# Attention softmax normalisation moved behind the transposes in the GAT weight pipeline, with the node-offset constant moved to module level

A Trainium2 kernel in raw Bass, reviewed for correctness before it was run.

## The reference

~~~python
import numpy as np
import jax
import jax.numpy as jnp
def _softmax(x, axis=-1):
    return jax.nn.softmax(x, axis=axis)
def _gelu(x):
    return jax.nn.gelu(x, approximate=True)
def _silu(x):
    return jax.nn.silu(x)
def _sigmoid(x):
    return jax.nn.sigmoid(x)
def _layernorm(x, axis=-1, eps=1e-05):
    m = jnp.mean(x, axis=axis, keepdims=True)
    v = jnp.var(x, axis=axis, keepdims=True)
    return (x - m) / jnp.sqrt(v + eps)
def _scatter_add(tgt, idx, src, axis=0):
    return tgt.at[idx].add(src)
def _segment_sum(src, seg, n):
    return jax.ops.segment_sum(src, seg, n)
kernel_name = 'mk_gnn_resnorm_d4_gnn_r32_be42ed'
def setup_inputs(seed: int=0):
    np.random.seed(seed)
    _w = jnp.asarray
    def _rec_inputs():
        import jax
        import jax.numpy as jnp
        _gk = jax.random.key(seed)
        x = -0.000202 + 1 * jax.random.normal(jax.random.fold_in(_gk, 1), (50000, 128), jnp.float32)
        src = jax.random.randint(jax.random.fold_in(_gk, 2), (25000,), 0, 50000, jnp.int32)
        dst = jnp.minimum((50000 * jax.random.uniform(jax.random.fold_in(_gk, 3), (25000,)) ** 2.0).astype(jnp.int32), 49999)
        _o = jnp.argsort(dst, stable=True)
        src = src[_o]
        dst = dst[_o]
        edge_attr_128 = -5.16925e-05 + 1.00005 * jax.random.normal(jax.random.fold_in(_gk, 12), (25000, 128), jnp.float32)
        edge_type_8 = jax.random.randint(jax.random.fold_in(_gk, 14), (25000,), 0, 8, jnp.int32)
        edge_weight = -0.00126848 + 0.999356 * jax.random.normal(jax.random.fold_in(_gk, 15), (25000,), jnp.float32)
        return (x, src, dst, edge_attr_128, edge_type_8, edge_weight)
    x, src, dst, edge_attr_128, edge_type_8, edge_weight = _rec_inputs()
    def _L0_gnn_setup():
        import jax, jax.numpy as jnp
        import numpy as np
        N_NODES = 50000
        def _gin_conv(x, src, dst, wa, ba, wb, bb):
            agg = jax.ops.segment_sum(x[src], dst, num_segments=N_NODES)
            h = x + agg
            h = jnp.maximum(h @ wa + ba, 0.0)
            return h @ wb + bb
        key = jax.random.key(seed)
        ks = jax.random.split(key, 8)
        E = 15625
        d_in, d_h, d_out, d_lat = (128, 64, 256, 128)
        x = jax.random.normal(ks[0], (N_NODES, d_in), dtype=jnp.float32)
        edge_index = jax.random.randint(ks[1], (2, E), 0, N_NODES, dtype=jnp.int64)
        edge_attr = jax.random.normal(ks[2], (E,), dtype=jnp.float32)
        def glorot(k, shape):
            fan_in, fan_out = shape
            lim = (6.0 / (fan_in + fan_out)) ** 0.5
            return jax.random.uniform(k, shape, jnp.float32, -lim, lim)
        return {'x': x, 'edge_index': edge_index, 'edge_attr': edge_attr, 'w1a': glorot(ks[3], (d_in, d_h)), 'b1a': jnp.zeros((d_h,), jnp.float32), 'w1b': glorot(ks[4], (d_h, d_h)), 'b1b': jnp.zeros((d_h,), jnp.float32), 'w2a': glorot(ks[5], (d_h, d_out)), 'b2a': jnp.zeros((d_out,), jnp.float32), 'w2b': glorot(ks[6], (d_out, d_out)), 'b2b': jnp.zeros((d_out,), jnp.float32), 'wl': glorot(ks[7], (d_out, d_lat)), 'bl': jnp.zeros((d_lat,), jnp.float32)}
    _L0_gnn_all = _L0_gnn_setup()
    _L0_gnn_in = {k: v for k, v in _L0_gnn_all.items() if k in ('w1a', 'b1a', 'w1b', 'b1b', 'w2a', 'b2a', 'w2b', 'b2b', 'wl', 'bl')}
    del _L0_gnn_all
    def _L1_gnn_setup():
        import jax, jax.numpy as jnp
        import numpy as np
        N_NODES = 50000
        N_EDGES = 25000
        N_RELS = 8
        N_BASES = 4
        IN_FEAT = 128
        OUT_FEAT = 128
        key = jax.random.key(seed)
        k = jax.random.split(key, 7)
        x = jax.random.normal(k[0], (N_NODES, IN_FEAT), dtype=jnp.float32)
        edge_norm = jax.random.uniform(k[1], (N_EDGES,), dtype=jnp.float32)
        bases = jax.random.normal(k[2], (N_BASES, IN_FEAT, OUT_FEAT), dtype=jnp.float32) * 0.05
        w_comp = jax.random.normal(k[3], (N_RELS, N_BASES), dtype=jnp.float32)
        edge_src = jax.random.randint(k[4], (N_EDGES,), 0, N_NODES, dtype=jnp.int32)
        edge_dst = jax.random.randint(k[5], (N_EDGES,), 0, N_NODES, dtype=jnp.int32)
        edge_type = jax.random.randint(k[6], (N_EDGES,), 0, N_RELS, dtype=jnp.int32)
        return {'x': x, 'edge_norm': edge_norm, 'bases': bases, 'w_comp': w_comp, 'edge_src': edge_src, 'edge_dst': edge_dst, 'edge_type': edge_type}
    _L1_gnn_all = _L1_gnn_setup()
    _L1_gnn_in = {k: v for k, v in _L1_gnn_all.items() if k in ('bases', 'w_comp')}
    del _L1_gnn_all
    def _L2_gnn_setup():
        import jax, jax.numpy as jnp
        import numpy as np
        N_NODES = 10000
        N_EDGES = 20000
        D_IN = 128
        D_OUT = 128
        key = jax.random.key(seed)
        k1, k2, k3 = jax.random.split(key, 3)
        x = jax.random.normal(k1, (N_NODES, D_IN), dtype=jnp.float32)
        W = jax.random.normal(k2, (D_OUT, D_IN), dtype=jnp.float32) * (1.0 / np.sqrt(D_IN))
        bias = jnp.zeros((D_OUT,), dtype=jnp.float32)
        edge_index = jax.random.randint(k3, (2, N_EDGES), 0, N_NODES, dtype=jnp.int64)
        return {'x': x, 'W': W, 'bias': bias, 'edge_index': edge_index}
    _L2_gnn_all = _L2_gnn_setup()
    _L2_gnn_in = {k: v for k, v in _L2_gnn_all.items() if k in ('W', 'bias')}
    del _L2_gnn_all
    def _L3_gnn_setup():
        import jax, jax.numpy as jnp
        import numpy as np
        N = 50000
        E = 25000
        D = 128
        DE = 128
        L = 3
        key = jax.random.key(seed)
        ks = jax.random.split(key, 10)
        s = 0.05
        return dict(x=jax.random.normal(ks[0], (N, D), jnp.float32), edge_index=jax.random.randint(ks[1], (2, E), 0, N, jnp.int32), edge_attr=jax.random.normal(ks[2], (E, DE), jnp.float32), W=jax.random.normal(ks[3], (L, D, D), jnp.float32) * s, att_src=jax.random.normal(ks[4], (L, D), jnp.float32) * s, att_dst=jax.random.normal(ks[5], (L, D), jnp.float32) * s, W_e=jax.random.normal(ks[6], (L, DE, D), jnp.float32) * s, att_edge=jax.random.normal(ks[7], (L, D), jnp.float32) * s, bias=jnp.zeros((L, D), jnp.float32), ln_gamma=jnp.ones((L, D), jnp.float32), ln_beta=jnp.zeros((L, D), jnp.float32))
    _L3_gnn_all = _L3_gnn_setup()
    _L3_gnn_in = {k: v for k, v in _L3_gnn_all.items() if k in ('W', 'att_src', 'att_dst', 'W_e', 'att_edge', 'bias', 'ln_gamma', 'ln_beta')}
    del _L3_gnn_all
    return {'x': x, 'src': src, 'dst': dst, 'edge_attr_128': edge_attr_128, 'edge_type_8': edge_type_8, 'edge_weight': edge_weight, 'L0_gnn_w1a': _L0_gnn_in['w1a'], 'L0_gnn_b1a': _L0_gnn_in['b1a'], 'L0_gnn_w1b': _L0_gnn_in['w1b'], 'L0_gnn_b1b': _L0_gnn_in['b1b'], 'L0_gnn_w2a': _L0_gnn_in['w2a'], 'L0_gnn_b2a': _L0_gnn_in['b2a'], 'L0_gnn_w2b': _L0_gnn_in['w2b'], 'L0_gnn_b2b': _L0_gnn_in['b2b'], 'L0_gnn_wl': _L0_gnn_in['wl'], 'L0_gnn_bl': _L0_gnn_in['bl'], 'L1_gnn_bases': _L1_gnn_in['bases'], 'L1_gnn_w_comp': _L1_gnn_in['w_comp'], 'L2_gnn_W': _L2_gnn_in['W'], 'L2_gnn_bias': _L2_gnn_in['bias'], 'L3_gnn_W': _L3_gnn_in['W'], 'L3_gnn_att_src': _L3_gnn_in['att_src'], 'L3_gnn_att_dst': _L3_gnn_in['att_dst'], 'L3_gnn_W_e': _L3_gnn_in['W_e'], 'L3_gnn_att_edge': _L3_gnn_in['att_edge'], 'L3_gnn_bias': _L3_gnn_in['bias'], 'L3_gnn_ln_gamma': _L3_gnn_in['ln_gamma'], 'L3_gnn_ln_beta': _L3_gnn_in['ln_beta']}
def reference(x, src, dst, edge_attr_128, edge_type_8, edge_weight, L0_gnn_w1a, L0_gnn_b1a, L0_gnn_w1b, L0_gnn_b1b, L0_gnn_w2a, L0_gnn_b2a, L0_gnn_w2b, L0_gnn_b2b, L0_gnn_wl, L0_gnn_bl, L1_gnn_bases, L1_gnn_w_comp, L2_gnn_W, L2_gnn_bias, L3_gnn_W, L3_gnn_att_src, L3_gnn_att_dst, L3_gnn_W_e, L3_gnn_att_edge, L3_gnn_bias, L3_gnn_ln_gamma, L3_gnn_ln_beta):
    import jax
    import jax.numpy as jnp
    def _L0_gnn_ref(x, edge_index, edge_attr, w1a, b1a, w1b, b1b, w2a, b2a, w2b, b2b, wl, bl):
        import jax, jax.numpy as jnp
        import numpy as np
        N_NODES = 50000
        def _gin_conv(x, src, dst, wa, ba, wb, bb):
            agg = jax.ops.segment_sum(x[src], dst, num_segments=N_NODES)
            h = x + agg
            h = jnp.maximum(h @ wa + ba, 0.0)
            return h @ wb + bb
        src, dst = (edge_index[0], edge_index[1])
        h = _gin_conv(x, src, dst, w1a, b1a, w1b, b1b)
        h = jnp.maximum(h, 0.0)
        h = _gin_conv(h, src, dst, w2a, b2a, w2b, b2b)
        return h @ wl + bl
    def _L1_gnn_ref(x, edge_norm, bases, w_comp, edge_src, edge_dst, edge_type):
        import jax, jax.numpy as jnp
        import numpy as np
        N_NODES = 50000
        N_EDGES = 25000
        N_RELS = 8
        N_BASES = 4
        IN_FEAT = 128
        OUT_FEAT = 128
        N = x.shape[0]
        R = w_comp.shape[0]
        W = jnp.einsum('rb,bio->rio', w_comp, bases)
        msg = x[edge_src] * edge_norm[:, None]
        seg = edge_type * N + edge_dst
        agg = jax.ops.segment_sum(msg, seg, num_segments=R * N)
        agg = agg.reshape(R, N, -1)
        out = jnp.einsum('rni,rio->no', agg, W)
        return out
    def _L2_gnn_ref(x, W, bias, edge_index):
        import jax, jax.numpy as jnp
        import numpy as np
        N_NODES = 10000
        N_EDGES = 20000
        D_IN = 128
        D_OUT = 128
        y = x @ W.T
        row, col = (edge_index[0], edge_index[1])
        n = x.shape[0]
        deg = jax.ops.segment_sum(jnp.ones_like(col, dtype=y.dtype), col, num_segments=n)
        deg_inv_sqrt = jnp.where(deg > 0, jax.lax.rsqrt(deg), 0.0)
        norm = deg_inv_sqrt[row] * deg_inv_sqrt[col]
        msg = norm[:, None] * y[row]
        out = jax.ops.segment_sum(msg, col, num_segments=n)
        return out + bias
    def _L3_gnn_ref(x, edge_index, edge_attr, W, att_src, att_dst, W_e, att_edge, bias, ln_gamma, ln_beta):
        import jax, jax.numpy as jnp
        import numpy as np
        N = 50000
        E = 25000
        D = 128
        DE = 128
        L = 3
        n = x.shape[0]
        src, dst = (edge_index[0], edge_index[1])
        ones = jnp.ones((src.shape[0],), x.dtype)
        deg = jax.ops.segment_sum(ones, dst, num_segments=n)
        loop_attr = jax.ops.segment_sum(edge_attr, dst, num_segments=n) / jnp.maximum(deg, 1.0)[:, None]
        loop = jnp.arange(n, dtype=src.dtype)
        src_f = jnp.concatenate([src, loop])
        dst_f = jnp.concatenate([dst, loop])
        ea_f = jnp.concatenate([edge_attr, loop_attr], axis=0)
        def layer(h_in, p):
            Wl, asl, adl, Wel, ael, bl, gl, bel = p
            h = h_in @ Wl
            a = (h @ asl)[src_f] + (h @ adl)[dst_f] + ea_f @ (Wel @ ael)
            a = jnp.where(a > 0, a, 0.2 * a)
            m = jax.ops.segment_max(a, dst_f, num_segments=n)
            ea = jnp.exp(a - m[dst_f])
            denom = jax.ops.segment_sum(ea, dst_f, num_segments=n)
            alpha = ea / denom[dst_f]
            out = jax.ops.segment_sum(h[src_f] * alpha[:, None], dst_f, num_segments=n) + bl
            mu = jnp.mean(out, axis=-1, keepdims=True)
            var = jnp.var(out, axis=-1, keepdims=True)
            out = (out - mu) * jax.lax.rsqrt(var + 1e-05) * gl + bel
            return (out, None)
        h, _ = jax.lax.scan(layer, x, (W, att_src, att_dst, W_e, att_edge, bias, ln_gamma, ln_beta))
        return h
    edge_index = jnp.stack([src, dst])
    x = _layernorm(x + _L0_gnn_ref(x, edge_index, edge_weight, L0_gnn_w1a, L0_gnn_b1a, L0_gnn_w1b, L0_gnn_b1b, L0_gnn_w2a, L0_gnn_b2a, L0_gnn_w2b, L0_gnn_b2b, L0_gnn_wl, L0_gnn_bl), axis=-1)
    x = _layernorm(x + _L1_gnn_ref(x, edge_weight, L1_gnn_bases, L1_gnn_w_comp, src, dst, edge_type_8), axis=-1)
    x = _layernorm(x + _L2_gnn_ref(x, L2_gnn_W, L2_gnn_bias, edge_index), axis=-1)
    x = _layernorm(x + _L3_gnn_ref(x, edge_index, edge_attr_128, L3_gnn_W, L3_gnn_att_src, L3_gnn_att_dst, L3_gnn_W_e, L3_gnn_att_edge, L3_gnn_bias, L3_gnn_ln_gamma, L3_gnn_ln_beta), axis=-1)
    return x
_drawn_inputs = setup_inputs
def setup_inputs(seed=0):
    import zlib
    import numpy as np
    out = dict(_drawn_inputs(seed))
    spreads = {'L0_gnn_b1a': (0.0, 0.334),
     'L0_gnn_b1b': (0.0, 0.1),
     'L0_gnn_b2a': (0.0, 0.1),
     'L0_gnn_b2b': (0.0, 0.1),
     'L0_gnn_bl': (0.0, 0.1),
     'L2_gnn_bias': (0.0, 0.1),
     'L3_gnn_bias': (0.0, 0.1),
     'L3_gnn_ln_gamma': (1.0, 0.2),
     'L3_gnn_ln_beta': (0.0, 0.1)}
    factors = {'edge_attr_128': 3.391,
     'L3_gnn_att_dst': 18.517,
     'L3_gnn_W_e': 3.203,
     'L3_gnn_att_edge': 3.432}
    for name, (base, spread) in spreads.items():
        noise = np.random.default_rng([zlib.crc32(name.encode()), seed]).standard_normal(out[name].shape)
        drawn = base * np.exp(spread * noise) if base else spread * noise
        out[name] = jnp.asarray(drawn.astype(out[name].dtype))
    for name, factor in factors.items():
        out[name] = (out[name] * factor).astype(out[name].dtype)
    return out
~~~

## The kernel before

This version passed the check below.

Parts that the change does not touch are left out, as marked.

~~~python
from contextlib import ExitStack
import numpy as np
import concourse.bass as bass
from concourse import mybir
F32 = mybir.dt.float32
I32 = mybir.dt.int32
BF16 = mybir.dt.bfloat16
ALU = mybir.AluOpType
ACT = mybir.ActivationFunctionType
AXX = mybir.AxisListType.X
N = 50000
E = 25000
D = 128
H = 64
CE = 127
G4 = 4
ROWP = 100
CHUNKS = 2 * ROWP
USED = -(-E // CE)
AG = CHUNKS // G4
SLOTS = 128 * CHUNKS
GN = 128 * G4
DG = -(-N // GN)
NPAD = DG * GN
XW = D + 4
MW = D + 1
COPIES = 28
RE = 2 * CE
EPS = 1e-5
FAR = 1 << 17
BIG = 1e30
UN = 4
FIRST = 24
EVERY = 5
NR = 3
XR = 6
L = 3
NODES = L * DG
BATCHES = ((0, 32), (32, 64), (64, ROWP))
READY = 96, 190, 290
NODE_TIME = 2.6, 2.6, 3.4
SUM_TIME = 2.6, 2.6, 5.0
HELD = 240
OWN_K = 4
BATCH_K = 7
LAYER_K = OWN_K + BATCH_K * len(BATCHES)
OWN_PE = 3
BATCH_PE = 6
LAYER_PE = OWN_PE + BATCH_PE * len(BATCHES)
def gat_plan():
    plan, at, n = [], 0.0, 0
    for layer in range(L):
        last = layer == L - 1
        own = [(layer, None, part) for part in range(4)]
        pieces = [(layer, b, part) for b in range(len(BATCHES)) for part in range(9 if b else 8)]
        begun, first, a, open_to, end = at, len(plan), 0, 0, AG + (5 if last else 4)
        while a < end or (last and n < NODES + 6):
            w = None
            if own and len(plan) > first + 1:
                w = own.pop(0)
            elif not own and pieces and at - begun >= READY[pieces[0][1]]:
                w = pieces.pop(0)
            held = last and a >= XR - 1 and at - begun < HELD
            i = None
            if a < end and (a < open_to or open_to == AG) and not held:
                i, a = (layer, a), a + 1
            m = None
            if n < NODES + 6:
                m, n = n, n + 1
# ... lines 70 to 113 left out
class Net:
# ... lines 115 to 117 left out
    def scope(self, phase):
        ctx = ExitStack()
        nc = self.nc
        def sb(name, shape, dt=F32):
            return ctx.enter_context(nc.sbuf_tensor(f"{phase}_{name}", shape, dt))
        def ps(name, shape=(128, 512)):
            return ctx.enter_context(nc.psum_tensor(f"{phase}_{name}", list(shape), F32))
        sems = []
        def sem(name):
            sems.append(nc.alloc_semaphore(name=f"{phase}_{name}"))
# ... lines 128 to 133 left out
    def part(self, name):
        mem = ExitStack()
        nc = self.nc
        def sb(n, shape, dt=F32):
            return mem.enter_context(nc.sbuf_tensor(f"{name}_{n}", shape, dt))
        def ps(n, shape=(128, 512)):
            return mem.enter_context(nc.psum_tensor(f"{name}_{n}", list(shape), F32))
        return mem, sb, ps
    def allocate(self, ctx):
        nc = self.nc
        self.begun = ctx.enter_context(nc.semaphore("begun"))
        self.got = ctx.enter_context(nc.semaphore("got"))
        self.x_copied = ctx.enter_context(nc.semaphore("x_copied"))
        def sb(name, shape, dt=F32):
            return ctx.enter_context(nc.sbuf_tensor(name, shape, dt))
        def dram(name, rows, width, dt=F32):
            return nc.dram_tensor(name, (rows, width), dt, kind="Internal").ap()
# ... lines 151 to 177 left out
        self.flags = nc.dram_tensor("t_flags", (SLOTS,), BF16, kind="Internal").ap()
        xw = nc.dram_tensor("t_xw", (NPAD * MW + SLOTS,), F32, kind="Internal").ap()
# ... lines 180 to 182 left out
    def allocate_early(self, ctx):
        nc = self.nc
        def sb(name, shape, dt=F32):
            return ctx.enter_context(nc.sbuf_tensor(name, shape, dt))
# ... lines 187 to 220 left out
    def weights_parts(self, sb, ps, sem):
# ... lines 222 to 277 left out
        def fold(dve):
# ... lines 279 to 331 left out
            nc.vector.tensor_copy(self.cxt[:], p_x[:, 0:3 * D].rearrange("p (l f) -> p l f", l=3)[:, :, 0]).then_inc(kept, 1)
        def turn(pe):
            pe.wait_ge(loaded, 16 * len(loads))
            pe.wait_ge(ready, 5)
# ... lines 336 to 357 left out
    def segments_parts(self, sb, ps, sem):
# ... lines 359 to 491 left out
        def gather_first(pool):
            nc.gpsimd.memset(self.msgs[:, USED:CHUNKS, :], 0.0).then_inc(padded, 1)
            pool.wait_ge(dst_ready, 1)
            self.resident_gather(self.dst_i, a["x"], D, self.got, range(FIRST))
        def turn(pe):
            pe.wait_ge(rows_done, 1)
            idp = self.ident[0:ROWP, 0:ROWP]
# ... lines 499 to 577 left out
    def norm_part(self, part, rows, st, mv, inv, chain):
# ... lines 579 to 591 left out
        else:
            chain.last()
            return nc.vector.reciprocal(inv, inv)
    def norm_shift(self, mv, rs, nb):
        return self.nc.vector.scalar_tensor_tensor(out=nb, in0=mv[:, :, 0], scalar=-1.0, in1=rs,
                                                   op0=ALU.mult, op1=ALU.mult)
    def norm_apply(self, out, rows, rs, nb, tiles=range(G4)):
        for j in tiles:
            last = self.nc.scalar.activation(out[:, j, :], rows[:, j, :], ACT.Identity,
# ... lines 601 to 604 left out
    def dense_part(self, block, sem, pool_program):
        nc, a = self.nc, self.a
        mem, sb, ps = self.part("de")
        with mem:
# ... lines 609 to 711 left out
            def _(act):
                def step(k, u):
# ... lines 714 to 733 left out
                    if live(k, u, 4, DG):
# ... lines 735 to 737 left out
                        wait(act, s["dve_v"], i - 5)
                        self.norm_apply(x1[:, w % 2], r[:, w % 2], rs[:, w, 0], nb[:, w]).then_inc(s["act_x1"], 1)
                    rectify(0)
                    if live(k, u, 6, DG):
# ... lines 742 to 765 left out
            def _(dve):
                link1 = Chain(dve, s["link1"], 7)
                def step(k, u):
                    i = UN * k + u
                    w3, w5 = (u - 3) % UN, (u - 5) % UN
                    def stats1(n):
                        if live(k, u, 3, DG):
# ... lines 773 to 775 left out
                            if n == 3:
                                link1(last)
                                link1(nc.vector.tensor_tensor(inv[:, w3, 1], mv[:, w3, :, 1], inv[:, w3, 0], ALU.mult))
                                link1(nc.vector.tensor_scalar(inv[:, w3, 1], inv[:, w3, 1], EPS, None, ALU.add))
                                nc.vector.reciprocal(inv[:, w3, 1], inv[:, w3, 1]).then_inc(s["dve_inv"], 1)
                    if live(k, u, 3, DG):
                        link1.group(i - 3)
# ... lines 783 to 790 left out
                    if live(k, u, 4, DG):
                        w = (u - 4) % UN
                        dve.wait_ge(s["act_rs"], i - 3)
                        self.norm_shift(mv[:, w], rs[:, w, 0], nb[:, w]).then_inc(s["dve_nb"], 1)
                    stats1(0)
                    if live(k, u, 6, DG):
# ... lines 797 to 807 left out
                    if live(k, u, 6, DG):
                        w = (u - 6) % UN
                        dve.wait_ge(s["act_sd2"], i - 5)
                        nc.vector.reciprocal(rs2[:, w], sd2[:, w]).then_inc(s["dve_rs2"], 1)
                    if live(k, u, 1, DG):
                        dve.wait_ge(s["pe_h1"], i)
# ... lines 814 to 1031 left out
    def phase_gin2(self):
        nc = self.nc
        ctx, sb, ps, sem = self.scope("g2")
        with ctx:
# ... lines 1036 to 1081 left out
            def _(pe):
                def terms(part):
# ... lines 1084 to 1094 left out
                    if part == 2:
                        pe.wait_ge(runs, 1)
                        for n in range(4):
                            t = nc.tensor.matmul(p_1[0:ROWP, n:n + 1], run4[0:1, n, 0:ROWP], one[:], start=True, stop=True)
# ... lines 1099 to 1172 left out
            def _(dve):
# ... lines 1174 to 1179 left out
                def terms(part):
# ... lines 1181 to 1196 left out
                    if part == 1:
                        dve.wait_ge(pe_ends, 1)
                        after(nc.vector.tensor_copy(edge4[:], p_0[0:1, 0:512].rearrange("o (n p) -> o n p", n=4)[:, :, 0:ROWP]))
                        for n in range(4):
                            last = nc.vector.tensor_tensor_scan(run4[:, n, 1:ROWP + 1], self.flag_goes[:], edge4[:, n], 0.0, ALU.mult, ALU.add)
                        last.then_inc(runs, 1)
                    if part == 2:
                        dve.wait_ge(pe_in, 1)
# ... lines 1205 to 1209 left out
                    if part == 3:
# ... lines 1211 to 1217 left out
                        deg = self.deg[:, :, 0]
                        nc.vector.tensor_scalar(tmp[:, 0, :], deg, 1.0, None, ALU.max).then_inc(fin, 1)
                        dve.wait_ge(fin, 1)
                        nc.vector.reciprocal(tmp[:, 1, :], tmp[:, 0, :]).then_inc(fin, 1)
                        nc.vector.tensor_scalar(tmp[:, 2, :], deg, 0.5, None, ALU.is_gt).then_inc(fin, 1)
                        dve.wait_ge(fin, 3)
# ... lines 1224 to 1228 left out
                def step(k, u):
# ... lines 1230 to 1264 left out
                    if live(k, u, 6, AG):
                        w = (u - 6) % UN
                        dve.wait_ge(s["act_rs"], i - 5)
                        self.norm_shift(mv[:, w], rs[:, w], nb[:, w]).then_inc(s["dve_nb"], 1)
                    if i in term_steps:
                        terms(term_steps.index(i))
# ... lines 1271 to 1273 left out
    def phase_rgcn(self):
        nc = self.nc
        ctx, sb, ps, sem = self.scope("rg")
        with ctx:
# ... lines 1278 to 1413 left out
            def _(dve):
                parts = Chain(dve, sem("parts"), 4)
                def step(k, u):
# ... lines 1417 to 1448 left out
                    if live(k, u, 6, AG):
                        w = (u - 6) % UN
                        dve.wait_ge(s["act_sd"], i - 5)
                        wait(dve, s["act_x2"], i - 6 - UN + 1)
                        nc.vector.reciprocal(rs[:, w], sd[:, w]).then_inc(s["dve_rs"], 1)
                        wait(dve, s["act_z"], i - 6 - UN + 1)
                        self.hold(dve, (s["dve_rs"], i - 5))
# ... lines 1456 to 1494 left out
    def phase_gcn(self):
        nc = self.nc
        ctx, sb, ps, sem = self.scope("gc")
        with ctx:
# ... lines 1499 to 1602 left out
            def _(dve):
                def step(k, u):
# ... lines 1605 to 1630 left out
                    if live(k, u, 5, AG):
                        w = (u - 5) % UN
                        dve.wait_ge(s["act_sd"], i - 4)
                        wait(dve, s["act_x3"], i - 5 - UN + 1)
                        nc.vector.reciprocal(rs[:, w], sd[:, w]).then_inc(s["dve_rs"], 1)
                    if live(k, u, 4, AG):
                        w = u % UN
# ... lines 1638 to 1641 left out
    def phase_gats(self):
# ... lines 1643 to 1645 left out
        with ctx:
# ... lines 1647 to 1655 left out
            run0 = edge[:, 1]; runf = sb("runf", [1, ROWP + 1]); runb = sb("runb", [1, ROWP + 1])
            runs = sb("runs", [1, ROWP + 1]); runq = sb("runq", [1, ROWP + 1]); gap = sb("gap", [1, 1]); fac = sb("fac", [1, 1])
            endneg = sb("endneg", [ROWP, 256]); openneg = sb("openneg", [ROWP, 256]); openrow = sb("openrow", [1, ROWP])
            f_col = sb("f_col", [128, 1]); carry = sb("carry", [128, 1])
            p_nt, p_at, p_q, p_w = ps("p_nt"), ps("p_at"), ps("p_q"), ps("p_w")
            p_nh = ps("p_nh", (128, 2, 512)); p_ah = ps("p_ah", (128, 2, 512))
            narr = [sem(f"narr{u}") for u in range(NR)]; aarr = [sem(f"aarr{u}") for u in range(NR)]; farr = [sem(f"farr{u}") for u in range(UN)]
            nout = [sem(f"nout{u}") for u in range(3)]; aout = [sem(f"aout{u}") for u in range(3)]
            got = [sem(f"got{b}") for b in range(len(BATCHES))]
            hn = sb("hn", [128, 2, 3, G4, XW])
            nhn, ahn = hn[:, 0], hn[:, 1]
            held = hn[:].rearrange("p a b j f -> p (a b) (j f)")[:, :, 0:GN].rearrange("p r (j f) -> p r j f", f=D)
            xn = sb("xn", [128, XR, G4, D]); sqy = sb("sqy", [128, 2, G4, D])
            ssn = sb("ssn", [128, 3, G4]); sdn = sb("sdn", [128, 3, G4]); ivn = sb("ivn", [128, 3, G4])
            ssa = sb("ssa", [128, 3, G4]); sda = sb("sda", [128, 3, G4]); iva = sb("iva", [128, 3, G4])
            xarrn = [sem(f"xarrn{u}") for u in range(XR)]; xout = [sem(f"xout{u}") for u in range(XR)]
            xarra = [sem(f"xarra{u}") for u in range(XR)]; xput = [sem(f"xput{u}") for u in range(XR)]
            xn_bet, xn_y, xn_sq, xn_ss, xn_sd, xn_inv, xn_act, xn_dve = (
                sem(n) for n in ("xn_bet", "xn_y", "xn_sq", "xn_ss", "xn_sd", "xn_inv", "xn_act", "xn_dve"))
            xa_bet, xa_y, xa_sq, xa_ss, xa_sd, xa_inv, xa_act, xa_dve = (
                sem(n) for n in ("xa_bet", "xa_y", "xa_sq", "xa_ss", "xa_sd", "xa_inv", "xa_act", "xa_dve"))
            pe_nt, act_nt, act_nq, pe_nq, pe_nh, dve_ninv, dve_nhn = (
                sem(n) for n in ("pe_nt", "act_nt", "act_nq", "pe_nq", "pe_nh", "dve_ninv", "dve_nhn"))
            act_aw, dve_aw, pe_at, dve_as, act_at, act_aq, pe_aq, pe_ah, dve_ainv, dve_ahn, act_att = (
                sem(n) for n in ("act_aw", "dve_aw", "pe_at", "dve_as", "act_at", "act_aq", "pe_aq", "pe_ah", "dve_ainv", "dve_ahn", "act_att"))
            act_sd = sem("act_sd")
            pe_k, dve_k, act_k, v = sem("pe_k"), sem("dve_k"), sem("act_k"), sem("v")
            m_out, gap_in, gap_out, fac_in, fac_pe, f_done, carried = (
                sem(n) for n in ("m_out", "gap_in", "gap_out", "fac_in", "fac_pe", "f_done", "carried"))
            idp = self.ident[0:ROWP, 0:ROWP]
            halves = lambda x: x.rearrange("q (p j) -> q j p", j=2)
            msg = lambda c: self.msgs[:, c, 0:D]
            NB = len(BATCHES) - 1
            FIRST2 = (L - 1) * DG
            SLOT2 = (L - 1) * AG
            roots = {}
            for n, a, w in plan:
                if n is not None and 0 <= n - 2 < NODES:
                    roots["n", n - 2] = len(roots) + 1
                if a is not None and 0 <= a[1] - 3 < AG:
                    roots["a", a[0] * AG + a[1] - 3] = len(roots) + 1
            batch_of = lambda g: [b for b, (r0, r1) in enumerate(BATCHES) if 2 * r0 <= g * G4 < 2 * r1][0]
            chunks_of = lambda b: min(USED, 2 * BATCHES[b][1]) - 2 * BATCHES[b][0]
            node_item = lambda i: i - FIRST2 if FIRST2 <= i < NODES else None
            n_item = lambda k: 0 <= k < DG
            a_item = lambda k: 0 <= k < AG
            block = ctx.enter_context(nc.Block())
            def rows_stored(eng, sems, count):
                for u in range(3):
                    eng.wait_ge(sems[u], 16 * ((count - u + 2) // 3))
            @block.gpsimd
            def _(pool):
                for layer in range(L):
                    if layer > 0:
                        rows_stored(pool, nout, layer * DG)
                        rows_stored(pool, aout, layer * AG)
                    for b, (r0, r1) in enumerate(BATCHES):
                        self.resident_gather(self.row_i, self.th[layer], XW, got[b], range(2 * r0, 2 * r1))
                for b in range(len(BATCHES)):
                    pool.wait_ge(got[b], 16 * chunks_of(b) * L)
                for g in range(AG):
                    pool.wait_ge(xa_act, g + 1)
                    pool.wait_ge(xa_dve, g + 1)
                    for j in self.filled(g):
# ... lines 1720 to 1785 left out
            def _(pe):
                def nodes(i):
# ... lines 1788 to 1794 left out
                    if 0 <= i - 2 < NODES:
# ... lines 1796 to 1800 left out
                        if g >= FIRST2:
                            k = g - FIRST2
                            if k < 2:
                                pe.wait_ge(dve_nhn, FIRST2)
                            wait(pe, xn_y, k - 1)
                            for j in range(G4):
# ... lines 1807 to 1839 left out
                def own_weights(layer, part):
                    k = layer * LAYER_K
                    if part == 0:
                        pe.wait_ge(dve_k, k + 1)
                        for n, x in enumerate((self.att_s[:, :, 2], own[:])):
                            for j in range(2):
                                t = nc.tensor.transpose(p_w[0:ROWP, n * 256 + j * 128:n * 256 + (j + 1) * 128], halves(x)[:, j, :], self.ident[:])
                        t.then_inc(pe_k, 1)
                    if part == 1:
                        pe.wait_ge(dve_k, k + 2)
                        nc.tensor.transpose(p_w[0:1, 0:ROWP], fill[:, 0:1], idp).then_inc(pe_k, 1)
                    if part == 2:
                        pe.wait_ge(dve_k, k + 3)
                        nc.tensor.matmul(p_w[0:ROWP, 128:129], run0[0:1, 1:ROWP + 1], one[0:1, 0:1], start=True, stop=True).then_inc(pe_k, 1)
                def weights(layer, b, part):
                    r0, r1 = BATCHES[b]
                    nr = r1 - r0
                    rows, idr = slice(r0, r1), self.ident[r0:r1, r0:r1]
                    seen = layer * LAYER_K + OWN_K + BATCH_K * b + part
                    if part == 0:
                        pe.wait_ge(got[b], 16 * chunks_of(b) * (layer + 1))
                        pe.wait_ge(dve_k, seen)
                        if b > 1:
                            pe.wait_ge(f_done, NB * layer + b - 1)
                        for j in range(2):
                            t = nc.tensor.matmul(p_w[rows, j * 128:(j + 1) * 128],
                                                 halves(self.msgs[:, :, D])[:, j, rows], self.ident[:], start=True, stop=True)
                        t.then_inc(pe_k, 1)
                    if part == 1:
                        pe.wait_ge(dve_k, seen)
                        nc.tensor.transpose(p_w[0:1, 256:256 + nr], fwd[rows, 255:256], idr)
                        nc.tensor.transpose(p_w[0:1, 384:384 + nr], bwd[rows, 0:1], idr).then_inc(pe_k, 1)
                    if part == 2:
                        pe.wait_ge(dve_k, seen)
                        nc.tensor.matmul(p_w[rows, 0:1], runf[0:1, r0:r1], one[0:1, 0:1], start=True, stop=True)
                        nc.tensor.matmul(p_w[rows, 1:2], runb[0:1, r0 + 1:r1 + 1], one[0:1, 0:1], start=True, stop=True).then_inc(pe_k, 1)
                    if part == 3 and b > 0:
                        pe.wait_ge(dve_k, seen)
                        nc.tensor.transpose(p_w[0:1, 8:8 + nr], mx[rows, 0:1], idr).then_inc(m_out, 1)
                    if part == 4:
                        pe.wait_ge(dve_k, seen)
                        nc.tensor.transpose(p_w[0:1, 256:256 + nr], fwd[rows, 255:256], idr)
                        nc.tensor.transpose(p_w[0:1, 384:384 + nr], bwd[rows, 0:1], idr).then_inc(pe_k, 1)
                    if part == 5:
                        pe.wait_ge(dve_k, seen)
                        nc.tensor.matmul(p_w[rows, 0:1], runs[0:1, r0:r1], one[0:1, 0:1], start=True, stop=True)
                        nc.tensor.matmul(p_w[rows, 1:2], runq[0:1, r0 + 1:r1 + 1], one[0:1, 0:1], start=True, stop=True).then_inc(pe_k, 1)
                    if part == 6:
                        pe.wait_ge(dve_k, seen)
                        if b > 0:
                            nc.tensor.transpose(p_w[0:1, 400:400 + nr], bwd[rows, 0:1], idr)
                        for n in range(2):
                            for j in range(2):
                                t = nc.tensor.transpose(p_w[:, (2 * n + j) * ROWP:(2 * n + j) * ROWP + nr], ex[rows, n, j * 128:(j + 1) * 128], idr)
                        t.then_inc(pe_k, 1)
                    if part == 7 and b > 0:
                        pe.wait_ge(fac_in, NB * layer + b)
                        nc.tensor.matmul(p_w[:, 508:509], one[0:1, :], fac[:], start=True, stop=True).then_inc(fac_pe, 1)
                for n, a, w in plan:
                    if n is not None:
                        nodes(n)
                    if a is not None:
                        sums(*a)
                    if w is not None:
                        if w[1] is None:
                            own_weights(w[0], w[2])
                        else:
                            weights(*w)
            @block.scalar
            def _(act):
                def node_square(k):
                    act.wait_ge(xn_y, k + 1)
                    wait(act, xn_ss, k)
                    nc.scalar.activation(sqy[:, 0], xn[:, k % XR], ACT.Square).then_inc(xn_sq, 1)
                def node_root(k):
                    act.wait_ge(xn_ss, k + 1)
                    wait(act, xn_inv, k - 2)
                    nc.scalar.activation(sdn[:, k % 3], ssn[:, k % 3], ACT.Sqrt, bias=self.eps[:], scale=1.0 / D).then_inc(xn_sd, 1)
                def node_result(k):
                    act.wait_ge(xn_inv, k + 1)
                    for j in range(2):
                        r = nc.scalar.activation(xn[:, k % XR, j, :], xn[:, k % XR, j, :], ACT.Copy, scale=ivn[:, k % 3, j:j + 1])
                    r.then_inc(xn_act, 1)
                def slot_square(k):
# ... lines 1924 to 1955 left out
                def sums(layer, i):
# ... lines 1957 to 1961 left out
                    if i < AG:
                        if i == 0 or batch_of(i) != batch_of(i - 1):
                            act.wait_ge(dve_k, layer * LAYER_K + OWN_K + BATCH_K * (batch_of(i) + 1))
                        for j in range(G4):
                            c = i * G4 + j
# ... lines 1967 to 1989 left out
                def weights(layer, b, part):
                    rows = slice(*BATCHES[b])
                    if part == 3:
                        act.wait_ge(dve_k, layer * LAYER_K + OWN_K + BATCH_K * b + 3)
                        nc.scalar.activation(ex[rows], ex[rows], ACT.Exp).then_inc(act_k, 1)
                    if part == 4 and b > 0:
                        act.wait_ge(gap_in, NB * layer + b)
                        nc.scalar.activation(gap[:], gap[:], ACT.Exp).then_inc(gap_out, 1)
                for n, a, w in plan:
                    if n is not None:
# ... lines 2000 to 2005 left out
            def _(dve):
# ... lines 2007 to 2025 left out
                def node_scale(k):
                    dve.wait_ge(xn_sd, k + 1)
                    wait(dve, xn_act, k - 2)
                    nc.vector.reciprocal(ivn[:, k % 3], sdn[:, k % 3]).then_inc(xn_inv, 1)
                    dve.wait_ge(xn_inv, k + 1)
                    nc.vector.tensor_tensor(xn[:, k % XR, 2:4, :], xn[:, k % XR, 2:4, :], self.over(ivn[:, k % 3, 2:4], D),
# ... lines 2032 to 2046 left out
                def slot_scale(k):
                    dve.wait_ge(xa_sd, k + 1)
                    wait(dve, xa_act, k - 2)
                    nc.vector.reciprocal(iva[:, k % 3], sda[:, k % 3]).then_inc(xa_inv, 1)
                    dve.wait_ge(xa_inv, k + 1)
                    j = G4 - 1
                    nc.vector.tensor_scalar(held[:, k % XR, j, :], held[:, k % XR, j, :], iva[:, k % 3, j:j + 1], None,
                                            ALU.mult).then_inc(xa_dve, 1)
                def nodes(i):
# ... lines 2056 to 2062 left out
                    if 0 <= i - 2 < NODES:
                        g = i - 2
                        dve.wait_ge(act_sd, roots["n", g])
                        if n_item(k):
                            wait(dve, xn_y, k - 1)
                            nc.vector.reciprocal(ninv[:, g % 2], nsd[:, g % 2]).then_inc(dve_ninv, 1)
                            dve.wait_ge(pe_nh, g + 1)
                            dve.wait_ge(dve_ninv, g + 1)
                            node_row(k, g)
                            return
                        wait(dve, dve_nhn, g - 1)
                        nc.vector.reciprocal(ninv[:, g % 2], nsd[:, g % 2]).then_inc(dve_ninv, 1)
                        dve.wait_ge(pe_nh, g + 1)
                        wait(dve, nout[g % 3], 16 * (g // 3))
                        dve.wait_ge(dve_ninv, g + 1)
                        self.gat_rows_out(nhn[:, g % 3], p_nh, ninv[:, g % 2]).then_inc(dve_nhn, 1)
                def sums(layer, i):
# ... lines 2080 to 2114 left out
                    if 0 <= i - 3 < AG:
                        s = layer * AG + k
                        dve.wait_ge(act_sd, roots["a", s])
                        if last:
                            wait(dve, xa_y, k - 1)
                            nc.vector.reciprocal(ainv[:, s % 2], asd[:, s % 2]).then_inc(dve_ainv, 1)
                            dve.wait_ge(pe_ah, s + 1)
                            dve.wait_ge(dve_ainv, s + 1)
                            slot_row(k, s)
                            return
                        wait(dve, dve_ahn, s - 1)
                        nc.vector.reciprocal(ainv[:, s % 2], asd[:, s % 2]).then_inc(dve_ainv, 1)
                        dve.wait_ge(pe_ah, s + 1)
                        wait(dve, aout[s % 3], 16 * (s // 3))
# ... lines 2129 to 2131 left out
                def own_weights(layer, part):
                    pe0 = layer * LAYER_PE
                    if part == 0:
# ... lines 2135 to 2140 left out
                        nc.vector.memset(run0, 0.0).then_inc(v, 1)
                        nc.vector.memset(runs[:], 0.0).then_inc(v, 1)
                        nc.vector.memset(runq[:], 0.0).then_inc(v, 1)
                        nc.vector.memset(runf[:], -BIG).then_inc(v, 1)
# ... lines 2145 to 2148 left out
                        after(nc.vector.scalar_tensor_tensor(out=own[:], in0=self.att_s[:, :, 0], scalar=self.ca[:, layer:layer + 1],
                                                             in1=self.att_s[:, :, 2], op0=ALU.add, op1=ALU.add))
                        nc.vector.tensor_tensor(own[:], own[:], self.deg[:, :, 1 + layer], ALU.add).then_inc(dve_k, 1)
                    if part == 1:
                        dve.wait_ge(pe_k, pe0 + 1)
# ... lines 2154 to 2158 left out
                        nc.vector.scalar_tensor_tensor(out=ownend[:], in0=self.notend[:], scalar=-BIG, in1=tm[:],
                                                       op0=ALU.mult, op1=ALU.add).then_inc(dve_k, 1)
                    if part == 2:
                        dve.wait_ge(pe_k, pe0 + 2)
                        after(nc.vector.tensor_copy(edge[:, 0, 0:ROWP], p_w[0:1, 0:ROWP]))
                        nc.vector.tensor_tensor_scan(run0[:, 0:ROWP][:, ::-1], self.flag_rows[:, 1, ::-1], edge[:, 0, 0:ROWP][:, ::-1], 0.0,
                                                     ALU.mult, ALU.add).then_inc(dve_k, 1)
                    if part == 3:
                        dve.wait_ge(pe_k, pe0 + 3)
# ... lines 2168 to 2170 left out
                        nc.vector.scalar_tensor_tensor(out=base[:], in0=fill[:], scalar=self.ca[0:ROWP, layer:layer + 1],
                                                       in1=self.edge_t[:, layer], op0=ALU.add, op1=ALU.add).then_inc(dve_k, 1)
                def weights(layer, b, part):
                    r0, r1 = BATCHES[b]
# ... lines 2175 to 2180 left out
                    if part == 1:
                        dve.wait_ge(pe_k, turned + 1)
                        dve.wait_ge(dve_k, known)
                        after(nc.vector.tensor_tensor(tm[rows], p_w[rows, 0:256], base[rows], ALU.add))
                        after(nc.vector.scalar_tensor_tensor(out=lo[rows], in0=tm[rows], scalar=0.2, in1=tm[rows], op0=ALU.mult, op1=ALU.max))
                        after(nc.vector.tensor_tensor(tm[rows], lo[rows], ownend[rows], ALU.max))
                        after(nc.vector.tensor_tensor_scan(fwd[rows], self.startneg[rows], tm[rows], -BIG, ALU.add, ALU.max))
                        nc.vector.tensor_tensor_scan(bwd[rows, ::-1], endneg[rows, ::-1], tm[rows, ::-1], -BIG,
                                                     ALU.add, ALU.max).then_inc(dve_k, 1)
                    if part == 2:
                        dve.wait_ge(pe_k, turned + 2)
# ... lines 2192 to 2194 left out
                        nc.vector.tensor_tensor_scan(runb[:, rows][:, ::-1], openrow[:, rows][:, ::-1], edge[:, 1, 0:nr][:, ::-1], -BIG,
                                                     ALU.add, ALU.max).then_inc(dve_k, 1)
                    if part == 3:
                        dve.wait_ge(pe_k, turned + 3)
                        dve.wait_ge(dve_k, known + 1)
                        after(nc.vector.tensor_copy(in2[rows], p_w[rows, 0:2]))
                        after(nc.vector.scalar_tensor_tensor(out=fwd[rows], in0=self.preneg[rows], scalar=in2[rows, 0:1], in1=fwd[rows],
                                                             op0=ALU.add, op1=ALU.max))
                        after(nc.vector.scalar_tensor_tensor(out=bwd[rows], in0=openneg[rows], scalar=in2[rows, 1:2], in1=bwd[rows],
                                                             op0=ALU.add, op1=ALU.max))
                        after(nc.vector.tensor_tensor(mx[rows], fwd[rows], bwd[rows], ALU.max))
                        after(nc.vector.tensor_tensor(ex[rows, 0], lo[rows], mx[rows], ALU.subtract))
                        nc.vector.tensor_tensor(ex[rows, 1], ownend[rows], mx[rows], ALU.subtract).then_inc(dve_k, 1)
                    if part == 4:
                        if b > 0:
                            dve.wait_ge(m_out, nb)
                            after(nc.vector.tensor_tensor(gap[:], runf[:, r0:r0 + 1], p_w[0:1, 8:9], ALU.subtract))
                            nc.vector.tensor_scalar(gap[:], gap[:], 0.0, None, ALU.min).then_inc(gap_in, 1)
                        dve.wait_ge(act_k, len(BATCHES) * layer + b + 1)
                        after(nc.vector.tensor_tensor(tm[rows], ex[rows, 0], ex[rows, 1], ALU.add))
                        after(nc.vector.tensor_tensor_scan(fwd[rows], self.goes[rows], tm[rows], 0.0, ALU.mult, ALU.add))
                        nc.vector.tensor_tensor_scan(bwd[rows, ::-1], self.notend[rows, ::-1], tm[rows, ::-1], 0.0,
                                                     ALU.mult, ALU.add).then_inc(dve_k, 1)
                    if part == 5:
                        dve.wait_ge(pe_k, turned + 4)
                        after(nc.vector.tensor_copy(edge[:, :, 0:nr], edges()))
                        if b > 0:
                            dve.wait_ge(gap_out, nb)
                            after(nc.vector.tensor_tensor(runs[:, r0:r0 + 1], runs[:, r0:r0 + 1], gap[:], ALU.mult))
                        after(nc.vector.tensor_tensor_scan(runs[:, r0 + 1:r1 + 1], self.flag_goes[:, rows], edge[:, 0, 0:nr],
                                                           runs[:, r0:r0 + 1] if b else 0.0, ALU.mult, ALU.add))
                        nc.vector.tensor_tensor_scan(runq[:, rows][:, ::-1], self.flag_rows[:, 1, rows][:, ::-1], edge[:, 1, 0:nr][:, ::-1], 0.0,
                                                     ALU.mult, ALU.add).then_inc(dve_k, 1)
                    if part == 6:
                        dve.wait_ge(pe_k, turned + 5)
                        dve.wait_ge(dve_k, known + 4)
                        after(nc.vector.tensor_copy(in2[rows], p_w[rows, 0:2]))
                        after(nc.vector.scalar_tensor_tensor(out=fwd[rows], in0=self.pre[rows], scalar=in2[rows, 0:1], in1=fwd[rows],
                                                             op0=ALU.mult, op1=ALU.add))
                        after(nc.vector.scalar_tensor_tensor(out=bwd[rows], in0=self.open[rows], scalar=in2[rows, 1:2], in1=bwd[rows],
                                                             op0=ALU.mult, op1=ALU.add))
                        after(nc.vector.tensor_tensor(fwd[rows], fwd[rows], bwd[rows], ALU.add))
                        after(nc.vector.tensor_tensor(fwd[rows], fwd[rows], tm[rows], ALU.subtract))
                        after(nc.vector.tensor_scalar(fwd[rows], fwd[rows], 1e-30, None, ALU.max))
                        after(nc.vector.reciprocal(bwd[rows], fwd[rows]))
                        after(nc.vector.tensor_tensor(ex[rows, 0], ex[rows, 0], bwd[rows], ALU.mult))
                        nc.vector.tensor_tensor(ex[rows, 1], ex[rows, 1], bwd[rows], ALU.mult).then_inc(dve_k, 1)
                    if part == 7:
                        dve.wait_ge(pe_k, turned + 6)
                        for n, x in enumerate((self.w_edge, self.w_self)):
                            after(nc.vector.tensor_copy(x[:, 2 * r0:2 * r1].rearrange("q (p j) -> q j p", j=2),
                                                        p_w[:, 2 * n * ROWP:2 * (n + 1) * ROWP].rearrange("q (j p) -> q j p", j=2)[:, :, 0:nr]))
                        if b > 0:
                            nc.vector.tensor_tensor(fac[:], runs[:, r0:r0 + 1], p_w[0:1, 400:401], ALU.mult).then_inc(fac_in, 1)
                        nc.vector.memset(gap[:], 0.0).then_inc(dve_k, 1)
                    if part == 8:
                        dve.wait_ge(fac_pe, nb)
                        nc.vector.tensor_copy(f_col[:], p_w[:, 508:509]).then_inc(f_done, 1)
                for n, a, w in plan:
                    if w is not None:
                        if w[1] is None:
                            own_weights(w[0], w[2])
                        else:
                            weights(*w)
                    if n is not None:
                        nodes(n)
                    if a is not None:
                        sums(*a)
def resnorm_gnn(nc, args, out):
    net = Net(nc, args, out)
    with ExitStack() as ctx:
        net.allocate(ctx)
        with ExitStack() as early:
            net.allocate_early(early)
            net.phase_start()
            net.phase_dense_gin1()
            net.phase_gin2()
            net.phase_rgcn()
            net.phase_gcn()
        net.phase_gats()
_INS = ["x", "x_map", "src", "dst", "x_t", "attr_t", "edge_type_8", "edge_weight", "L0_gnn_w1a", "L0_gnn_b1a",
        "L0_gnn_w1b", "L0_gnn_b1b", "L0_gnn_w2a", "L0_gnn_b2a", "L0_gnn_w2b", "L0_gnn_b2b", "L0_gnn_wl",
        "L0_gnn_bl", "L1_gnn_bases", "L1_gnn_w_comp", "L2_gnn_W", "L2_gnn_bias", "L3_gnn_W",
        "L3_gnn_att_src", "L3_gnn_att_dst", "L3_gnn_W_e", "L3_gnn_att_edge", "L3_gnn_bias",
        "L3_gnn_ln_gamma", "L3_gnn_ln_beta"]
def kernel(**inputs):
# ... lines 2281 to 2295 left out
    for name in _INS:
        a = np.ascontiguousarray(inputs[name])
        arrays[f"in_{name}"] = a
        args[name] = nc.dram_tensor(f"in_{name}", a.shape, mybir.dt.from_np(a.dtype), kind="ExternalInput").ap()
    out = nc.dram_tensor("out_rows", (N, D), F32, kind="ExternalOutput").ap()
# ... lines 2301 to 2304 left out
~~~

## The change

The attention weights of each batch were divided by their segment sums in the row layout, where only 32 to 36 partitions are active and each Vector instruction runs over 256 columns. The change transposes the raw exponentials together with the clamped sums. It then takes one reciprocal and two multiplies in the 128-partition layout, where a row has only 2 * nr elements, and the multiplies replace the two plain copies out of PSUM. The carry factor takes its own one-element reciprocal. `FIRST2` becomes a module constant beside `NODES`.

~~~diff
--- before.py
+++ after.py
@@ -35,8 +35,9 @@
 NR = 3
 XR = 6
 L = 3
 NODES = L * DG
+FIRST2 = (L - 1) * DG
 BATCHES = ((0, 32), (32, 64), (64, ROWP))
 READY = 96, 190, 290
 NODE_TIME = 2.6, 2.6, 3.4
 SUM_TIME = 2.6, 2.6, 5.0
@@ -1685,9 +1686,8 @@
             idp = self.ident[0:ROWP, 0:ROWP]
             halves = lambda x: x.rearrange("q (p j) -> q j p", j=2)
             msg = lambda c: self.msgs[:, c, 0:D]
             NB = len(BATCHES) - 1
-            FIRST2 = (L - 1) * DG
             SLOT2 = (L - 1) * AG
             roots = {}
             for n, a, w in plan:
                 if n is not None and 0 <= n - 2 < NODES:
@@ -1886,12 +1886,12 @@
                         nc.tensor.matmul(p_w[rows, 1:2], runq[0:1, r0 + 1:r1 + 1], one[0:1, 0:1], start=True, stop=True).then_inc(pe_k, 1)
                     if part == 6:
                         pe.wait_ge(dve_k, seen)
                         if b > 0:
-                            nc.tensor.transpose(p_w[0:1, 400:400 + nr], bwd[rows, 0:1], idr)
-                        for n in range(2):
+                            nc.tensor.transpose(p_w[0:1, 400:400 + nr], fwd[rows, 0:1], idr)
+                        for n, x in enumerate((ex[rows, 0], ex[rows, 1], fwd[rows])):
                             for j in range(2):
-                                t = nc.tensor.transpose(p_w[:, (2 * n + j) * ROWP:(2 * n + j) * ROWP + nr], ex[rows, n, j * 128:(j + 1) * 128], idr)
+                                t = nc.tensor.transpose(p_w[:, (2 * n + j) * 64:(2 * n + j) * 64 + nr], x[:, j * 128:(j + 1) * 128], idr)
                         t.then_inc(pe_k, 1)
                     if part == 7 and b > 0:
                         pe.wait_ge(fac_in, NB * layer + b)
                         nc.tensor.matmul(p_w[:, 508:509], one[0:1, :], fac[:], start=True, stop=True).then_inc(fac_pe, 1)
@@ -2234,19 +2234,20 @@
                         after(nc.vector.scalar_tensor_tensor(out=bwd[rows], in0=self.open[rows], scalar=in2[rows, 1:2], in1=bwd[rows],
                                                              op0=ALU.mult, op1=ALU.add))
                         after(nc.vector.tensor_tensor(fwd[rows], fwd[rows], bwd[rows], ALU.add))
                         after(nc.vector.tensor_tensor(fwd[rows], fwd[rows], tm[rows], ALU.subtract))
-                        after(nc.vector.tensor_scalar(fwd[rows], fwd[rows], 1e-30, None, ALU.max))
-                        after(nc.vector.reciprocal(bwd[rows], fwd[rows]))
-                        after(nc.vector.tensor_tensor(ex[rows, 0], ex[rows, 0], bwd[rows], ALU.mult))
-                        nc.vector.tensor_tensor(ex[rows, 1], ex[rows, 1], bwd[rows], ALU.mult).then_inc(dve_k, 1)
+                        nc.vector.tensor_scalar(fwd[rows], fwd[rows], 1e-30, None, ALU.max).then_inc(dve_k, 1)
                     if part == 7:
                         dve.wait_ge(pe_k, turned + 6)
+                        turn = lambda n: p_w[:, 128 * n:128 * (n + 1)].rearrange("q (j p) -> q j p", j=2)[:, :, 0:nr]
+                        share = own[:, 0:2 * nr].rearrange("q (j p) -> q j p", j=2)
+                        after(nc.vector.reciprocal(share, turn(2)))
                         for n, x in enumerate((self.w_edge, self.w_self)):
-                            after(nc.vector.tensor_copy(x[:, 2 * r0:2 * r1].rearrange("q (p j) -> q j p", j=2),
-                                                        p_w[:, 2 * n * ROWP:2 * (n + 1) * ROWP].rearrange("q (j p) -> q j p", j=2)[:, :, 0:nr]))
+                            after(nc.vector.tensor_tensor(x[:, 2 * r0:2 * r1].rearrange("q (p j) -> q j p", j=2), turn(n), share, ALU.mult))
                         if b > 0:
-                            nc.vector.tensor_tensor(fac[:], runs[:, r0:r0 + 1], p_w[0:1, 400:401], ALU.mult).then_inc(fac_in, 1)
+                            after(nc.vector.reciprocal(gap[:], p_w[0:1, 400:401]))
+                            nc.vector.tensor_tensor(fac[:], runs[:, r0:r0 + 1], gap[:], ALU.mult).then_inc(fac_in, 1)
+                            dve.wait_ge(fac_in, nb)
                         nc.vector.memset(gap[:], 0.0).then_inc(dve_k, 1)
                     if part == 8:
                         dve.wait_ge(fac_pe, nb)
                         nc.vector.tensor_copy(f_col[:], p_w[:, 508:509]).then_inc(f_done, 1)
~~~

## The check

The check is the build for the chip, then a run in the instruction-level simulator with its race detector on. The run must end, and the outputs must be finite and agree with the reference within bounds. The ways it can end:

A. it passes
B. a data race: two accesses to the same memory (SBUF, PSUM or DRAM) that nothing orders, a PSUM bank conflict among them
C. a semaphore race: a wait that different increments can meet, or an increment or clear that is not ordered with a wait and can change what the wait sees
D. deadlock or hang: instructions wait on each other for ever, whether the build finds the cycle, the simulator stops, or the run times out
E. NaN or inf turns up in an output or on the way
F. wrong values: finite, but they differ from the reference by more than the check allows
G. a read of memory that was never written or still holds another tile's data, or an access out of bounds
H. the build refuses the kernel: no space, an operand or instruction that the hardware rules do not allow, or a check of the builder such as low-precision accumulation
I. the chip stops the program with an error

## The review, before the run

**PSUM layout of `p_w`.** The six transposes now start at `(2 * n + j) * 64`, and nr is 32, 32 or 36. They occupy 0–35, 64–99, 128–163, 192–227, 256–291 and 320–355 at most. The row at `400:400 + nr` ends at 436 and the factor column is 508, so nothing overlaps inside the 512-column bank. `turn(n)` views `128 * n` to `128 * (n + 1)` as two halves of 64 and keeps `0:nr`. Those are exactly the written columns on all 128 partitions, so no unwritten word is read.

**PE against DVE on `p_w`.** PE part 6 waits `dve_k >= seen`, that is base + 6. Parts 1 to 6 each increment `dve_k` once, and the last operation of part 6, the clamp, now carries that increment. DVE part 7 waits `pe_k >= turned + 6`; the incrementing PE parts are 0, 1, 2, 4, 5 and 6, so the last transpose supplies the sixth. `BATCH_K` = 7 and `BATCH_PE` = 6 still hold.

The next PE write to the bank is `p_w[:, 508:509]`, behind `fac_in`. All four DVE reads of `p_w` go through `after` before the operation that increments `fac_in`. For b = 0 the next PE write is part 0 of the next batch, behind the `dve_k` of the closing memset. No bank conflict opens.

**`ex`, now written last by ScalarE.** PE reads `ex` without waiting on `act_k`. DVE part 4 waits `act_k` before it reads `ex`, and its later `dve_k` increments reach PE, so the order is transitive. The next layer's DVE writes to `ex` and `fwd` come after part 7 has seen the transposes finish.

**`own` as scratch (least trusted).** `share` overwrites `own[:, 0:2 * nr]`, at most 72 columns. `halves(own[:])` sits beside `halves(self.att_s[:, :, 2])`, so `own` should be 128 × 200. Its visible reader is PE `own_weights` part 0, whose `pe_k` increment DVE awaits in own part 1, long before part 7. The next layer rewrites all of `own` with the `scalar_tensor_tensor` before PE transposes it again. The plan cannot mix layers, because the last slots open only after the pieces finish. The allocation and a few lines of the own parts are not shown, so a hidden reader is the remaining doubt.

**`gap` and `fac`.** DVE waited `gap_out` in part 5, so ScalarE is finished with `gap` before the reciprocal writes it. The reciprocal goes through `after`, `fac` reads it, and `dve.wait_ge(fac_in, nb)` precedes the memset. `fac_in` rises once per batch with b > 0. Its value is therefore NB * layer + b, the number PE awaits, and `nb` is used the same way for `m_out` and `fac_pe`. DVE increments before it waits, so no cycle appears. Part 8 waits `fac_pe` before `fac` can be rewritten.

**Operand rules.** Each new multiply has one PSUM and one SBUF input, within the limit on the Trainium skill's page "PSUM — Partial Sum Buffer". The SBUF inputs of the `fac` product both start at partition 0. Shapes agree as [128, 2, nr] throughout.

**Index order.** The old copies and the new multiplies both use `q (p j) -> q j p`, and half j still takes columns `j * 128` onward.

**Numerics.** The clamp at 1e-30 still precedes the reciprocal, so the largest reciprocal is 1e30 and finite. Each exponent has its segment maximum subtracted, so no exponential exceeds 1. The sums stay finite, and zeros in the identity cannot make NaN. `fac` is still the run sum times one over the first slot's denominator; the transposed column changes from `bwd`, the old reciprocal, to `fwd`, with `reciprocal(gap...)` added.

**`FIRST2`.** `L` and `DG` are defined above it, and the value is the same.

Chances: A 90, B 3, C 1, D 1, E 1, F 2, G 1, H 1, I 0.
Forecast: A

## The result

The version passed the check. It also gave the right result on a Trainium2 chip.

## Which parts matter

Each of these was run through the same check:

- the change without its part at lines 1689 to 1689 (from `FIRST2 = (L - 1) * DG`) of the kernel before: passed the check
- the change without its part at lines 2238 to 2248 (from `after(nc.vector.tensor_scalar(fwd[rows], fwd[rows], 1e-30, None, ALU.m`) of the kernel before: read memory that it had not written, or went out of bounds ("RuntimeError: Attempt to read data for psum tensor t_p_w (id: 41) accessed memory that's potentially conflicting with /   - gc_p_g (line 125, ")

## Why

**Write and read maps of `p_w` agree.** PE part 6 writes six blocks at `(2 * n + j) * 64`, each nr columns wide (32, 32 or 36). DVE part 7 reads them through `turn`, with pieces of 64 cut to `[:, :, 0:nr]`. The highest block ends at 356, below the row at `400:400 + nr` and the column at 508.

The run without the part at lines 2238 to 2248 shows that PE's side cannot move without DVE's; the reverse was not run. There PE wrote with stride 64, while the old copy read `p_w[:, 2 * n * ROWP:2 * (n + 1) * ROWP]`, in halves of 100.

- In the first batch (n = 0, nr = 32), the second half of that read is columns 100–131. The transposes had written 64–95 and 128–159.
- Earlier writers shown in this phase, such as `p_w[0:ROWP, ...]` in `own_weights`, cover only partitions 0–99. As far as the shown code goes, partitions 100–127 at columns 100–127 therefore still belonged to an earlier tensor.
- The tool stopped with "Attempt to read data for psum tensor t_p_w (id: 41) accessed memory that's potentially conflicting with" and named `gc_p_g`. This fits, although the message printed gives no column.

The variant also kept the old use of column 400 as a reciprocal, while PE now puts the sum there. The run stopped on the read, so the effect of that mismatch was not seen.

**Counts are unchanged.** The clamp on `fwd` carries the `dve_k` increment that the second multiply carried before. Each batch still gives seven `dve_k` and six `pe_k`, as `BATCH_K` and `BATCH_PE` say. If the clamp lost its increment, PE part 6 would stop at `pe.wait_ge(dve_k, seen)`; not run.

**PE does not overwrite what DVE still reads.** For b > 0 the four PSUM reads of part 7 pass through `after` before the product that increments `fac_in`, and PE writes column 508 only after `pe.wait_ge(fac_in, NB * layer + b)`. For b = 0 the closing memset's `dve_k` holds PE back. The body of `after` is not shown; it is used in the same way in the earlier version that passed.

**`gap` as scratch.** ScalarE has released `gap` by the `gap_out` wait of part 5. The product into `fac` now reads `gap`, and the closing memset rewrites it, so `dve.wait_ge(fac_in, nb)` was added between the two. Leaving it out would leave that read and write with no wait between them; not run.

**`own` as scratch.** `share` takes at most 72 of its columns on 128 partitions. PE read `own` in own part 0, and DVE awaited that in own part 1. The next layer rewrites `own` before PE transposes it again. The allocation and parts of the plan are left out, so the passing run closes this point rather than a visible line.

**Numbers.** The clamp at 1e-30 still comes before either reciprocal, so each stays at or below about 1e30. `fac` is still the running sum divided by the first slot's denominator; the reciprocal is now taken after the transpose.

**`FIRST2`.** The run that kept the old local definition passed, so moving it plays no part in the result.

The runs do not show which of the waits are strictly needed, nor how much time was gained.

## On a chip

This version also gave the right result on a Trainium2 chip, so little is left open here. In general, the Trainium skill's page "PSUM — Partial Sum Buffer" says that colliding reads near the edge of the overlap window can return wrong data without the error being raised, so the written order around `p_w` matters more than one clean run.

## The review in hindsight

The forecast was right. The deciding step was the comparison of written and read columns: "Those are exactly the written columns on all 128 partitions, so no unwritten word is read." The left-out run confirms that this was the place to check, because PE's side alone fails there.

The place named as least trusted, `own`, turned out harmless. The review marked its hidden readers as an open doubt, which was fair.

One step went further than the visible code: "The plan cannot mix layers, because the last slots open only after the pieces finish." The lines of `gat_plan` that raise `open_to` are left out. That reason was therefore an inference stated as fact. The conclusion itself has visible support: `own` and `pieces` are built anew for each layer, and no piece is taken while `own` is not empty.

The counts for `dve_k`, `pe_k` and `fac_in` were worked from code lines and hold.

## What to carry to other kernels

When a change moves the column stride of a PSUM scratch bank, write out the columns and partitions for both writer and reader with real numbers, since changing PE's side alone ended here in a refused read of bytes that conflicted with an earlier tensor. Count partitions as well as columns: earlier writes over 100 partitions do not cover a read of 128. When an increment moves to a different last instruction, recount the increments of each trip against every wait.
